# A change to a kernel

A Trainium2 kernel in raw Bass. Each change is traced through the code before it is run; then its result is given, and at the end why.

## The inputs

From the reference program:

~~~python
kernel_name = 'mk_gps_d1_gnn_r8_34b063'
~~~

The reference program's inputs, by name, type and shape:

~~~text
x: float32 [6250, 256]
src: int32 [206250]
dst: int32 [206250]
L0_gnn_W: float32 [256, 256]
L0_gnn_b: float32 [256]
L0_mix_w_qkv: float32 [1536, 256]
L0_mix_w_out: float32 [256, 512]
L0_mix_b_out: float32 [256]
L0_ffn_gate_w: float32 [256, 8]
L0_ffn_gate_b: float32 [8]
L0_ffn_w1: float32 [8, 256, 1024]
L0_ffn_b1: float32 [8, 1024]
L0_ffn_w2: float32 [8, 1024, 256]
L0_ffn_b2: float32 [8, 256]
~~~

## The kernel

This version passes the check below. Parts that the changes do not touch are left out, as marked.

~~~python
import concourse.bass as bass
import numpy as np
from concourse import mybir
from contextlib import ExitStack
# ... lines 5 to 10 stand in the diff
AX = mybir.AxisListType
P = 128
N = 6250
D = 256
DC = D // P
E = 206250
NB = -(-N // P)
NPAD = NB * P
LAST = N - (NB - 1) * P
EP = -(-E // P)
TAIL = E - (P - 1) * EP
HT = 16
NBE = NB + NB % 2
LOW = 64
HIGH = NPAD // LOW
HS = -(-EP // HT)
NT = HS * HT
HBUF = 4
HFIRST = 11
HLEAD = 2
# ... lines 31 to 43 left out
XMAX = E // SLOT + 1
H = 8
DH = 64
INNER = H * DH
IC = INNER // P
NE = 8
FF = 1024
FC = FF // P
# ... lines 52 to 54 left out
CLAST = CAP - (CT - 1) * P
CEVEN = -(-CAP // 2) * 2
HSCALE = 2048.0
TOKW = 2 * D
# ... lines 59 to 67 stand in the diff
G_PAIR, G_FIRST = 5, 3
EB = 7
assert NB % EB == 0
KSTEP = 256.0
# ... lines 72 to 80 left out
def build(nc, x, src, dst, gnn_w, gnn_b, w_qkv, w_out, b_out, gate_w, gate_b, w1, b1, w2, b2, out):
    ctx = ExitStack()
    def sb(name, shape, dt=F32):
        return ctx.enter_context(nc.sbuf_tensor(name, shape, dt))
    def sem(name):
        return ctx.enter_context(nc.semaphore(name))
# ... lines 87 to 92 left out
    def room(stack, name, shape, dt=F32):
        return stack.enter_context(nc.sbuf_tensor(name, shape, dt, side="right"))
    reg_a = room(early, "reg_a", [P, NB * D])
    reg_c = room(early, "reg_c", [P, 8800])
    reg_e = room(early, "reg_e", [P, 4416])
# ... lines 98 to 100 left out
    w1_hi, w1_lo = (room(ctx, f"w1_{n}", [P, DC, FF], F32R) for n in ("hi", "lo"))
    w2_hi, w2_lo = (room(ctx, f"w2_{n}", [P, FC, D], F32R) for n in ("hi", "lo"))
    xT_hi, xT_lo = (room(ctx, f"xT_{n}", [P, DC, CROWS], F32R) for n in ("hi", "lo"))
    y_fine, y_nan = (room(ctx, f"y_{n}", [P, D], I32) for n in ("fine", "nan"))
    reg_b = sb("reg_b", [P, NB * D])
    reg_d = sb("reg_d", [P, 3328])
    xn_all = reg_a[:, 0:NB * D].rearrange("p (t d) -> p t d", t=NB)
# ... lines 108 to 115 left out
    WN = DC * FF
    h_all = reg_b[:, :].bitcast(F16).rearrange("p (t d) -> p t d", t=NB)
    w1_raw = reg_b[:, 0:WN].rearrange("p (c f) -> p c f", c=DC)
    w2_raw = reg_b[:, WN:2 * WN].rearrange("p (f d) -> p f d", f=FC)
    GXN = CT * TOKW
# ... lines 121 to 130 stand in the diff
    head_lo = head_oh[:, 0:P * 16].rearrange("p (t v) -> p t v", t=16)
    head_eq, head_lt = (head_oh[:, (P + k * NBE) * 16:(P + (k + 1) * NBE) * 16].rearrange("p (t v) -> p t v", t=16)
                        for k in range(2))
    src_raw = reg_c[:, 0:NT].bitcast(I32)
# ... lines 135 to 137 left out
    assert 2 * NT <= HBUF * (LOW + HIGH) * HT // 2
    oh_lo, oh_hi = [], []
    for _ in range(HBUF):
# ... lines 141 to 171 left out
    wkv_nat = reg_e[:, 0:2048].rearrange("p (c d) -> p c d", c=8)
    wkv_f = reg_e[:, 0:2048].rearrange("p (c e) -> p c e", c=DC)
    wout_nat = reg_e[:, 2048:3072].rearrange("p (c d) -> p c d", c=DC)
    b1_nat = reg_e[0:NE * FC, 3072:3200]
    kv_mean = reg_e[:, 3200:3232]
    sq = reg_e[:, 0:2048].rearrange("p (m d) -> p m d", m=2)
    k_sb = reg_e[:, 2048:3072].rearrange("p (m d) -> p m d", m=2)
    v_sb = reg_e[:, 3072:4096].rearrange("p (m d) -> p m d", m=2)
    r_sb = reg_e[:, 0:1024].rearrange("p (c d) -> p c d", c=IC)
    bd_sb = reg_e[:, 2048:2560].rearrange("p (c d) -> p c d", c=IC)
# ... lines 182 to 188 stand in the diff
    tiny = reg_e[:, 4096:4416]
    iota_v = sb("iota_v", [P, P], F16)
    iota_h = sb("iota_h", [P, 2 * NB], F16)
    iota_k = sb("iota_k", [P, SLOT])
    ident = sb("ident", [P, P])
# ... lines 194 to 200 stand in the diff
    iota_64 = sb("iota_64", [P, NE * CT])
    rev_8 = sb("rev_8", [P, NE])
    node_0 = sb("node_0", [P, NB])
    node_1 = sb("node_1", [P, NB])
# ... lines 205 to 213 left out
    more_at = sb("more_at", [1, 64], I32)
# ... lines 215 to 218 left out
    deg = sb("deg", [P, NB])
    deg_sd = sb("deg_sd", [P, NB])
    deg_rs = sb("deg_rs", [P, NB])
    wkv_hl = reg_w[:, 0:2048].bitcast(F16).rearrange("p (l c e) -> p l c e", l=2, c=DC)
    wq, woutT = (reg_w[:, k:k + 1024].rearrange("p (c d) -> p c d", c=IC) for k in (2048, 3072))
    mix_hl = sb("mix_hl", [P, 2, DC, D], F16)
    norm_bc, gnn_b_bc = sb("norm_bc", [P, D]), sb("gnn_b_bc", [P, D])
    mix_bc, b_out_bc = sb("mix_bc", [P, D]), sb("b_out_bc", [P, D])
    gate_w_sb = sb("gate_w_sb", [P, DC, NE])
# ... lines 228 to 234 left out
    gw_hl = x_t[:, :, :].rearrange("p m d -> p (m d)").bitcast(F16).rearrange("p (l c d) -> p l c d", l=2, c=DC)
    hist_sb = sb("hist_sb", [LOW, HIGH])
# ... lines 237 to 245 left out
    def small(n=1):
        a = next(names)
        for _ in range(n - 1):
# ... lines 249 to 252 left out
    f_ss, f_nr, f_nc, f_rn, f_sd2, f_rstd = (small(2) for _ in range(6))
    f_bn = [small(6) for _ in range(2)]
    f_mv = small(4).rearrange("p (m s) -> p m s", s=2)
    r_log, r_diff, r_eq, r_exp, r_cum = (small(2 * NE).rearrange("p (m e) -> p m e", m=2) for _ in range(5))
    r_hot = small(NE).bitcast(F16).rearrange("p (m e) -> p m e", m=2)
    r_top, r_first, r_sum, r_prb, r_pos, r_drop, r_base, r_place, r_low, r_high = (small(2) for _ in range(10))
    r_slot, r_low_i, r_high_i = (small(2).bitcast(I32) for _ in range(3))
# ... lines 260 to 262 left out
    bank = [ctx.enter_context(nc.psum_tensor(f"bank{k}", [P, 512], F32)) for k in range(8)]
    kv_ps = (bank[1:3], bank[5:7])
    dots_ps = bank[3]
    kvT_ps = bank[4]
    hw_ps = bank[0][:, 0:D]
    hist_ps = bank[7][0:LOW, 0:HIGH]
    deg_ps = bank[7][:, 128:128 + NB]
    head_ps, end_ps = bank[0][:, 0:NB], bank[7][:, 192:192 + NB]
    degT_ps, more_ps = bank[7][0:NB, 256:384], bank[7][0:1, 384:384 + NB]
# ... lines 272 to 278 stand in the diff
    mix_ps = bank[7][:, :].rearrange("p (m d) -> p m d", m=2)
    r_ps, m_ps, mix_n2 = (bank[1], bank[7]), bank[7], bank[7][:, 0:D]
    gate_ps = bank[7][:, 0:2 * NE].rearrange("p (m e) -> p m e", m=2)
    total_ps = bank[7][:, 0:NE]
    cum_ps = bank[4][:, 384:384 + 2 * NE].rearrange("p (m e) -> p m e", m=2)
# ... lines 284 to 288 left out
    edge_set, end_ready, degin_set, degT_ready, more_set, more_ready, more_out = (
        sem(n) for n in ("edge_set", "end_ready", "degin_set", "degT_ready", "more_set", "more_ready", "more_out"))
    slots_in, key_int, key_mask = sem("slots_in"), sem("key_int"), sem("key_mask")
    in_rt, rin_set = sem("in_rt"), sem("rin_set")
    hi_set, hi16_set, hist_out, deg_ready = sem("hi_set"), sem("hi16_set"), sem("hist_out"), sem("deg_ready")
    wT_ready, wT_out = sem("wT_ready"), sem("wT_out")
    hot_ready, hot_used, hist_done = sem("hot_ready"), sem("hot_used"), sem("hist_done")
    deg_set, deg_rt, deg_ok = sem("deg_set"), sem("deg_rt"), sem("deg_ok")
    ln_act, ln_var, ln_rec, ln_bias, xn_set = (sem(n) for n in ("ln_act", "ln_var", "ln_rec", "ln_bias", "xn_set"))
    edge_pool = sem("edge_pool")
    h_hi, h_lo, h_pool = sem("h_hi"), sem("h_lo"), sem("h_pool")
    dve_pre, b_in, gw_in = sem("dve_pre"), sem("b_in"), sem("gw_in")
    xnT_set, hw_ready, hw_out = sem("xnT_set"), sem("hw_ready"), sem("hw_out")
    passed, base_set, kv_v = sem("passed"), sem("base_set"), sem("kv_v")
    key_set, key_ready, key_out, tiles_set, tile_ready, tile_out = (
        sem(n) for n in ("key_set", "key_ready", "key_out", "tiles_set", "tile_ready", "tile_out"))
# ... lines 305 to 309 left out
    kv_ready, kv_sq, k_out, kv_dve, kv_root, v_out, dots_done = (
        sem(n) for n in ("kv_ready", "kv_sq", "k_out", "kv_dve", "kv_root", "v_out", "dots_done"))
    bd_zero = sem("bd_zero")
    wkv_prep, mix_prep = sem("wkv_prep"), sem("mix_prep")
    WKV = {n: i + 1 for i, n in enumerate((
        "mean_set", "sq_set", "n2_ready", "norm_set", "norm_rt", "unit_set", "unit_hi", "wkv_set"))}
    MIX = {n: i + 1 for i, n in enumerate((
        "bd_set", "r_ready", "r_out", "m_ready", "m_out", "mix_sq_set", "mix_n2_ready", "mix_max", "mix_rt", "mix_unit",
# ... lines 318 to 338 left out
    def main_phase(eng, gnn, prepare, first, second, tail):
        for b in range(3):
            gnn(b, b % 2, lambda place: prepare(b, place))
        def pair(q):
            gnn(q * 2 + 3, 1, lambda place: first(q, place))
            gnn(q * 2 + 4, 0, lambda place: second(q, place))
        pair(0)
        with eng.Fori(1, NQ - 2) as q:
# ... lines 347 to 358 stand in the diff
        return isinstance(q, int) and q == 0
    def fixed(b, n):
        return isinstance(b, int) and b == n
    def blocks_of(q):
        return 1 if isinstance(q, int) and q == NQ else 2
    def apart(eng):
        eng.sem_inc(passed, 1)
    def more_rounds(eng, b, work):
        first = eng.value_load(more_at[0:1, ds(b, 1)], min_val=0, max_val=XMAX)
        last = eng.value_load(more_at[0:1, ds(b + 1, 1)], min_val=0, max_val=XMAX)
        with eng.If(first < last):
            with eng.Fori(first, last) as r:
                work(r)
    def sum_part(s):
# ... lines 373 to 381 stand in the diff
        with eng.Fori(1, NE // 2 - 1) as i:
            for k in range(2):
                expert(i * 2 + k, k, True)
        expert(NE - 2, 0, True)
        expert(NE - 1, 1, False)
    def filled(e, eng):
        return eng.value_load(tokens[0:1, ds(e, 1)], min_val=0, max_val=N)
    def if_filled(eng, count, g, work, signals, also=None):
# ... lines 390 to 392 left out
        with eng.If(count > GROUPS[g][0] * P):
            work()
        with eng.Else():
            for signal, before, n in signals:
                eng.wait_ge(signal, before)
                eng.sem_inc(signal, n)
            if also:
                also()
    def columns(g):
        t0, n = GROUPS[g]
        return slice(t0 * P, min((t0 + n) * P, CEVEN))
# ... lines 404 to 410 left out
    def _(sp):
# ... lines 412 to 419 left out
        sp.dma_start(wkv_nat, wv[:, IC:3 * IC, :]).then_inc(wkv_in, 16)
        sp.dma_start(gw_f, gnn_w.rearrange("(c p) d -> p c d", p=P)).then_inc(gw_in, 16)
        for g, (t, n) in enumerate(XG):
# ... lines 423 to 425 left out
            sp.dma_start(xn_all[:, t:t + n, :],
                         x[t * P:(t + n) * P, :].rearrange("(t p) d -> p t d", p=P)).then_inc(x_in[g], 16)
        sp.dma_start(xn_all[0:LAST, NB - 1, :], x[(NB - 1) * P:N, :]).then_inc(x_in[3], 16)
# ... lines 429 to 432 left out
        sp.dma_start(wq[:, :, :], wv[:, 0:IC, :]).then_inc(w_in2, 16)
        sp.dma_start(gate_w_sb[:, :, :], gate_w.rearrange("(c p) d -> p c d", p=P)).then_inc(w_in2, 16)
        sp.dma_start(gnn_b_bc[:, :], gnn_b.rearrange("(a d) -> a d", a=1).to_broadcast([P, D])).then_inc(b_in, 16)
        sp.dma_start(b_out_bc[:, :], b_out.rearrange("(a d) -> a d", a=1).to_broadcast([P, D])).then_inc(b_in, 16)
        sp.dma_start(gate_b_bc[:, :], gate_b.rearrange("(a d) -> a d", a=1).to_broadcast([P, NE])).then_inc(b_in, 16)
        def pair_rows(rows, q):
            first, n = q * (2 * P), 2 * P
            if blocks_of(q) == 1:
                n = LAST if rows is x or rows is out else P
            rows = rows[ds(first, n), :]
# ... lines 443 to 495 left out
    def _(pool):
        g = nc.gpsimd
        g.memset(src_raw[:, TAIL:NT], NPAD - 1).then_inc(pads_set, 1)
        g.memset(xn_all[:, NB - 1, :], 0.0).then_inc(pads_set, 1)
# ... lines 500 to 534 left out
        g.memset(ones[:, :], 1.0).then_inc(consts, 1)
# ... lines 536 to 548 left out
        def pace():
            q, i = divmod(n_paced[0], G_PAIR)
            if i == 0:
                pool.wait_ge(hot_used, HBUF + HFIRST - 1 + HBUF * q)
# ... lines 553 to 555 left out
        def rows_of(b0):
            for b in range(b0, b0 + EB):
                if b0:
                    pace()
                g.indirect_dma_start(out=dst_rows[:, b, :].bitcast(I32), out_offset=None, in_=dst_table,
                                     in_offset=bass.IndirectOffsetOnAxis(ap=row_i[:, b:b + 1], axis=0)
                                     ).then_inc(rows_in[b0 // EB % 2], 16)
        def starts_of(b0):
            at = slice(b0, b0 + EB)
            pool.wait_ge(rows_in[b0 // EB % 2], 16 * EB * (b0 // EB // 2 + 1))
# ... lines 566 to 569 left out
            while n > 1:
                half = n - n // 2
# ... lines 572 to 575 left out
            g.tensor_copy(edge_i[:, at], edge_0[:, at]).then_inc(edge_set, 1)
        def slots_of(b0):
            pool.wait_ge(edge_set, b0 // EB + 1)
# ... lines 579 to 611 left out
        def block_keys(b, k):
            pool.wait_ge(key_int, b + 1)
            apart(pool)
            g.tensor_copy(key_deg[:, :], deg_k[:, ds(b, 1)])
            g.tensor_copy(key_t[k][:, :, :], key_i).then_inc(key_mask, 1)
            pool.wait_ge(key_mask, b * 2 + 1)
            apart(pool)
            g.tensor_scalar(key_off[:, :], iota_k[:, :], key_deg[:, :], 0.0, ALU.subtract, ALU.max).then_inc(key_mask, 1)
            pool.wait_ge(key_mask, b * 2 + 2)
            apart(pool)
            g.tensor_tensor(key_t[k][:, 0, :], key_t[k][:, 0, :], key_off, ALU.add).then_inc(key_set, 1)
        def h_part(tiles):
            for t in tiles:
# ... lines 625 to 627 left out
                g.tensor_tensor(h_all[:, t, D:2 * D], left, h_all[:, t, 0:D], ALU.subtract).then_inc(h_pool, 1)
                if t > H_POOL[0]:
                    pool.wait_ge(h_pool, t - H_POOL[0])
        pool.wait_ge(degin_set, 3)
        block_keys(0, 0)
        pool.wait_ge(deg_ok, 1)
        pool.wait_ge(hw_out, H_POOL[-1] + 1)
# ... lines 635 to 637 left out
        pool.wait_ge(end_ready, 1)
        pool.wait_ge(more_out, 1)
# ... lines 640 to 647 left out
        def first(q):
# ... lines 649 to 667 left out
        pool.wait_ge(b_in, 48)
# ... lines 669 to 735 left out
    def _(act):
        a = nc.scalar
        act.sem_inc(tile_out, len(tile_ps))
# ... lines 739 to 742 left out
        a.activation(hi16, hi_i.unsqueeze(2).to_broadcast([P, NT, 2]), ACT.Copy).then_inc(hi16_set, 1)
        def weights_out(n):
            act.wait_ge(wT_ready, max(n + 1, 4))
            ps = wT_ps[n]
            if n < 4:
                ins = a.activation(wkv_f[:, :, 2 * n * P:(2 * n + 2) * P].rearrange("p c (m e) -> p m c e", m=2),
                                   ps[:, :].rearrange("p (m c e) -> p m c e", m=2, c=DC), ACT.Copy)
            elif n < 6:
                ins = a.activation(woutT[:, :, (n - 4) * P:(n - 3) * P], ps[:, :].rearrange("p (c d) -> p c d", c=IC),
                                   ACT.Copy)
            else:
                ins = a.activation(b1_cols[:, :], ps[:, 0:NE * FC], ACT.Copy)
            ins.then_inc(wT_out, 1)
        def node_rows(t):
            return xn_all[:, ds(t, 1), :].rearrange("p a d -> p (a d)")
        def ln_means(q):
            for m in range(blocks_of(q)):
                ins = a.activation(ln_junk[m], node_rows(q * 2 + m), ACT.Copy, scale=-1.0 / D, accum_out=ln_nm[:, m:m + 1])
            ins.then_inc(ln_act, 1)
        def ln_vars(q):
# ... lines 763 to 770 left out
            a.activation(ln_sd[:, 0:w], ln_sq[:, 0:w], ACT.Sqrt, bias=eps[:, :], scale=1.0 / D).then_inc(ln_var, 1)
        def ln_rows(q):
            act.wait_ge(ln_bias, q + 1)
            if not fixed(q, 0):
                act.wait_ge(kvT_ready, q)
            apart(act)
            for m in range(blocks_of(q)):
                ins = a.activation(xn_t[:, m, :], node_rows(q * 2 + m), ACT.Identity, bias=ln_nb[:, m:m + 1],
                                   scale=ln_rs[:, m:m + 1])
            ins.then_inc(xn_set, 1)
        def high_T(q):
# ... lines 782 to 784 left out
            a.activation(xnT_t[:, 0, 0:w, :], kvT_ps[:, 0:w * D].rearrange("p (m d) -> p m d", m=w), ACT.Copy,
                         scale=HSCALE).then_inc(kvT_out, 1)
        def kv_squares(q, m):
            act.wait_ge(kv_ready, q * 4 + 2 * m + 1)
            a.activation(sq[:, m, 0:INNER], kv_ps[m][0][:, :], ACT.Square, scale=HSCALE ** -2)
            act.wait_ge(kv_ready, q * 4 + 2 * m + 2)
            a.activation(sq[:, m, INNER:2 * INNER], kv_ps[m][1][:, :], ACT.Square, scale=HSCALE ** -2
                         ).then_inc(kv_sq, 1)
            a.activation(k_sb[:, m, :], kv_ps[m][0][:, :], ACT.Copy, scale=HSCALE ** -2).then_inc(k_out, 1)
            act.wait_ge(hw_ready, q * 2 + m + 1)
            apart(act)
            a.activation(node_rows(q * 2 + m), hw_ps, ACT.Copy).then_inc(hw_out, 1)
        def kv_roots(q, m):
            act.wait_ge(kv_dve, q * 2 + m + 1)
            at = slice(m * 2 * H, (m + 1) * 2 * H)
            a.activation(kv_sd[:, at], kv_var[:, at], ACT.Sqrt, scale=1.0 / DH).then_inc(kv_root, 1)
# ... lines 801 to 804 left out
        def key_evac(b, k):
            act.wait_ge(key_ready, b + 1)
            a.activation(kT[k], twice(key_ps), ACT.Copy).then_inc(key_out, 1)
        def kv_pair(q):
            nxt, stat = after(q, 1), after(q, 2)
            kv_squares(q, 0)
            if nxt is not None:
                ln_rows(nxt)
# ... lines 813 to 823 stand in the diff
        def roots():
            act.wait_ge(deg_set, 1)
# ... lines 826 to 838 stand in the diff
                weights_out(n)
            act.wait_ge(x_in[0], 16)
            ln_means(0)
            ln_vars(0)
            act.wait_ge(gw_in, 16)
            act.wait_ge(wkv_prep, WKV["mean_set"])
            a.activation(wkv_sq, wkv_f, ACT.Square)
            a.activation(gw_sq, gw_f, ACT.Square).then_inc(wkv_prep, 1)
# ... lines 847 to 853 left out
            for n in range(4, 7):
                weights_out(n)
            act.wait_ge(wkv_prep, WKV["unit_set"])
            a.activation(wkv_hl[:, 0], wkv_f, ACT.Copy, scale=HSCALE)
# ... lines 858 to 868 stand in the diff
        def half_out(b, k):
            act.wait_ge(agg_out, b + 1)
            act.wait_ge(agg_done, b + 1)
            apart(act)
            a.activation(agg_lo[:, k, :], agg_ps[k][:, D:2 * D], ACT.Copy, scale=rin[:, ds(b, 1)]).then_inc(agg_half, 1)
        def more(b, k):
            def work(r):
                act.wait_ge(x_keyT, r + 1)
                apart(act)
                a.activation(x_kT, twice(key_ps), ACT.Copy).then_inc(x_keyT_out, 1)
                for s in range(SLOTS):
                    act.wait_ge(x_tile, r * SLOTS + s + 1)
                    apart(act)
# ... lines 882 to 887 stand in the diff
                act.wait_ge(tile_ready, b * SLOTS + s + 1)
                apart(act)
                tile_evac(k, s, s % len(tile_ps)).then_inc(tile_out, 1)
                if s == 0 and not last_block(b):
                    key_evac(b + 1, 1 - k)
                if fin:
                    fin(s)
# ... lines 895 to 901 stand in the diff
                                       ACT.Copy, scale=1.0 / N)
                ins.then_inc(mix_prep, 1)
            if (b, s) == (1, 3):
                act.wait_ge(mix_prep, MIX["m_ready"])
                a.activation(mix_f.rearrange("p c d -> p (c d)"), m_ps[:, :], ACT.Copy).then_inc(mix_prep, 1)
            if (b, s) == (2, 1):
                act.wait_ge(mix_prep, MIX["mix_max"])
                a.activation(mix_bc[:, :], mix_bc[:, :], ACT.Sqrt).then_inc(mix_prep, 1)
            if (b, s) == (2, 8):
                act.wait_ge(mix_prep, MIX["mix_unit"])
                a.activation(mix_hl[:, 0], mix_f, ACT.Copy, scale=HSCALE).then_inc(mix_prep, 1)
        def first(q, s):
            w = blocks_of(q)
            if s == 8:
                act.wait_ge(fin_scaled, q * 2 + 2)
                a.activation(relu_h[:, 0:w, :], g_s[:, 0:w, :], ACT.Relu).then_inc(fin_relu, 1)
            if s == 9:
                act.wait_ge(fin_relu, q + 1)
                for m in range(w):
                    ins = a.activation(sq_junk[m], relu_h[:, m, :], ACT.Square, accum_out=f_ss[:, m:m + 1])
# ... lines 922 to 925 left out
        def second(q, s):
# ... lines 927 to 930 left out
            if s == 9:
                act.wait_ge(fin_xn2T, q + 1)
                a.activation(xn2T[:, 0:w, :], tp_ps[:, 0:w * D].rearrange("p (m d) -> p m d", m=w), ACT.Copy
# ... lines 934 to 937 left out
        def tail():
# ... lines 939 to 941 left out
            for q in (NQ - 1, NQ):
                for s in range(SLOTS):
                    first(q, s)
                for s in range(SLOTS):
                    second(q, s)
        main_phase(act, gnn, prepare, first, second, tail)
        def high_w1(e):
            act.wait_ge(w1_in, (e + 1) * 16)
            a.activation(w1_hi[:, :, :], w1_raw, ACT.Copy).then_inc(w1_hi_set, 1)
        def high_w2(e):
            act.wait_ge(w2_in, (e + 1) * 16)
            a.activation(w2_hi[:, :, :], w2_raw, ACT.Copy).then_inc(w2_hi_set, 1)
        def high_rows(e, ps):
            for p in ps:
                act.wait_ge(xT_ready, e * XG2 + p + 1)
                a.activation(xT_hi[:, :, p * 2 * P:(p + 1) * 2 * P],
                             bank[XB + p % 2][:, :].rearrange("p (c n) -> p c n", c=DC), ACT.Copy).then_inc(xT_hi_set, 1)
# ... lines 959 to 965 left out
        def expert(e, k, more):
            count = filled(e, act)
            def hidden(g):
                at = columns(g)
                w = at.stop - at.start
                for f in range(FC):
# ... lines 972 to 975 left out
                    a.activation(hid_full[f % 2][:, 0:w], bank[f % 4][:, 0:w], ACT.Relu,
                                 bias=b1_cols[:, ds(e * FC + f, 1)]).then_inc(hid_full_set, 1)
                    act.wait_ge(hid_full_set, n + 5)
                    a.activation(hid_hi[:, f, at], hid_full[f % 2][:, 0:w], ACT.Copy).then_inc(hid_hi_set, 1)
            def scale(g):
# ... lines 981 to 1001 left out
    def _(pe):
# ... lines 1003 to 1007 left out
        pe.sem_inc(hot_used, HBUF)
# ... lines 1009 to 1025 left out
        def hist(s, k, last=False):
            pe.wait_ge(hot_ready, s + 1)
            for t in range(HT):
                ins = t_.matmul(hist_ps, oh_lo[k][:, t, :], oh_hi[k][:, t, :], start=False,
                                stop=last and t == HT - 1)
            ins.then_inc(hist_done if last else hot_used, 1)
        def column_norms():
# ... lines 1033 to 1035 left out
            for h in range(2):
                for c in range(DC):
                    t_.matmul(wkv_n2[h][:, :], ones[:, :], wkv_sq[:, c, h * INNER:(h + 1) * INNER], start=(c == 0),
                              stop=(c == DC - 1))
            for c in range(DC):
                ins = t_.matmul(gw_n2, ones[:, :], gw_sq[:, c, :], start=(c == 0), stop=(c == DC - 1))
            ins.then_inc(wkv_prep, 1)
        def early_steps():
            pe.wait_ge(consts, 3)
            t_.matmul(hist_ps, zeros16[:, 0:LOW], zeros16[:, 0:HIGH], start=True, stop=False)
# ... lines 1046 to 1055 left out
            for s in range(HFIRST):
                hist(s, s % HBUF)
# ... lines 1058 to 1065 left out
                if s == 8:
                    pe.wait_ge(wkv_prep, WKV["norm_set"])
                    t_.matmul(dots_ps[:, :], zeros16[:, 0:P], zeros16[:, 0:512], start=True, stop=False
                              ).then_inc(dots_done, 2)
            pe.wait_ge(wkv_prep, WKV["wkv_set"])
            pe.wait_ge(wT_out, 7)
        def tiles_T(q):
            w = blocks_of(q)
            pe.wait_ge(xn_set, q + 1)
            if fixed(q, NQ):
# ... lines 1076 to 1080 left out
        def thirds(out_ps, m, right):
            for n, (lx, lw) in enumerate(HALVES):
                for c in range(DC):
                    ins = t_.matmul(out_ps, xnT_t[:, lx, m, c * P:(c + 1) * P], right(lw, c), start=(n + c == 0),
                                    stop=(n == 2 and c == DC - 1))
            return ins
        def kv_rows(q, m):
# ... lines 1088 to 1091 left out
            if not (fixed(q, 0) and m == 0):
                pe.wait_ge(hw_out, q * 2 + m)
            thirds(hw_ps, m, lambda l, c: gw_hl[:, l, c, :]).then_inc(hw_ready, 1)
        def kv_sums(q, m):
            pe.wait_ge(k_out, q * 2 + m + 1)
            pe.wait_ge(v_out, q * 2 + m + 1)
            for c in range(IC):
                ins = t_.matmul(dots_ps[:, c * P:(c + 1) * P], v_sb[:, m, c * P:(c + 1) * P],
                                k_sb[:, m, c * P:(c + 1) * P], start=False, stop=(fixed(q, NQ) and c == IC - 1))
            ins.then_inc(dots_done, 1)
        def kv_pair(q, beside):
            kv_rows(q, 0)
            if not fixed(q, 0):
                kv_sums(q - 1, 1)
            beside(0)
            if not fixed(q, NQ):
                kv_rows(q, 1)
                tiles_T(q + 1)
                beside(1)
            kv_sums(q, 0)
            beside(2)
            beside(3)
# ... lines 1114 to 1121 stand in the diff
            ins.then_inc(deg_ready, 1)
            pe.wait_ge(edge_set, NB // EB)
            t_.matmul(end_ps, next_row, edge_0[:, 0:NB], start=True, stop=False)
            t_.matmul(end_ps, next_col, edge_0[:, 1:NB + 1], start=False, stop=True).then_inc(end_ready, 1)
        def keys_T(lo, hi):
            for w, of in enumerate((lo, hi)):
                for half in range(2):
                    ins = t_.matmul(key_ps[half * 64:half * 64 + 64, w, :], of, ident16[:, half * 64:half * 64 + 64],
                                    start=True, stop=True)
            return ins
        def block_keys(b, k):
            pe.wait_ge(key_set, b + 1)
# ... lines 1134 to 1159 stand in the diff
                        ins = t_.matmul(m_ps[:, d * D:(d + 1) * D], wq[:, c, d * P:(d + 1) * P], r_sb[:, c, :],
                                        start=(c == 0), stop=(c == IC - 1))
                ins.then_inc(mix_prep, 1)
            if (b, s) == (1, 10):
                pe.wait_ge(mix_prep, MIX["mix_sq_set"])
                for c in range(DC):
                    ins = t_.matmul(mix_n2, ones[:, :], mix_sq[:, c, :], start=(c == 0), stop=(c == DC - 1))
                ins.then_inc(mix_prep, 1)
        def build(c, s, bk):
            for i in range(GROUP):
                ins = t_.matmul(tile_ps[bk][:, i * 2 * NB:(i + 1) * 2 * NB], lo_ring[c][:, s % CG * GROUP + i, :],
                                hi_ring[c][:, s % CG * GROUP + i, :], start=True, stop=True)
            return ins
        def sum_up(k, parts, first=False):
            for h in parts:
                ins = t_.matmul(agg_ps[k][:, :], AT[k][:, h, :], h_all[:, h, :], start=(first and h == 0), stop=False)
            return ins
        def more(b, k):
            def work(r):
                pe.wait_ge(x_key, r + 1)
                pe.wait_ge(key_out, NB if fixed(b, NB - 1) or fixed(b, NB - 2) else b + 3)
                apart(pe)
                keys_T(x_keys[:, 0, :], x_keys[:, 1, :]).then_inc(x_keyT, 1)
                pe.wait_ge(tile_out, NB * SLOTS + len(tile_ps) if fixed(b, NB - 1) else b * SLOTS + (2 * SLOTS + len(tile_ps)))
# ... lines 1184 to 1195 left out
        def gnn(b, k, fin):
            for s in range(SLOTS):
                if s % CG == 0:
                    pe.wait_ge(tiles_set, b * CHUNKS + (s // CG + 1))
                pe.wait_ge(tile_out, b * SLOTS + (s + 1))
                apart(pe)
                build(s // CG, s, s % len(tile_ps)).then_inc(tile_ready, 1)
                if s == 0 and not last_block(b):
                    if k == 0:
                        fin(-1)
                    block_keys(b + 1, 1 - k)
                if not fixed(b, 0) and sum_part(s):
                    if s == 1:
                        pe.wait_ge(tile_out, b * SLOTS + len(tile_ps))
# ... lines 1210 to 1215 stand in the diff
                more(b - 1, 1 - k)
        def first(q, s):
            w = blocks_of(q)
# ... lines 1219 to 1222 left out
            if s == 4:
                if fixed(q, 0):
                    pe.wait_ge(mix_prep, MIX["mix_set"])
# ... lines 1226 to 1231 left out
        def second(q, s):
# ... lines 1233 to 1240 left out
            if s == 11:
                pe.wait_ge(fin_xn2T_out, q + 1)
                for m in range(w):
                    for c in range(DC):
                        ins = t_.matmul(gate_ps[:, m, :], xn2T[:, m, c * P:(c + 1) * P], gate_w_sb[:, c, :],
                                        start=(c == 0), stop=(c == DC - 1))
# ... lines 1247 to 1262 left out
        def tail():
            for s in range(5):
                first(NQ - 1, s)
            pe.wait_ge(tile_out, NB * SLOTS + len(tile_ps))
# ... lines 1267 to 1269 left out
            for s in range(5, SLOTS):
                first(NQ - 1, s)
            for s in range(SLOTS):
                second(NQ - 1, s)
            for s in range(SLOTS):
                first(NQ, s)
# ... lines 1276 to 1281 left out
        main_phase(pe, gnn, prepare, first, second, tail)
        def rows_T(e, k, ps):
            for p in ps:
                if fixed(e, 0):
# ... lines 1286 to 1290 left out
                for i in range(2):
                    for c in range(DC):
# ... lines 1293 to 1333 left out
    def _(dve):
        v_ = nc.vector
# ... lines 1336 to 1343 left out
        v_.memset(more_at[:, :], 0).then_inc(base_set, 1)
# ... lines 1345 to 1370 left out
        def early_steps():
            groups = wkv_f.rearrange("p c (h d) -> p (c h) d", d=DH)
            wkv_heads = wkv_f.rearrange("p c (h d) -> p c h d", d=DH)
            for s in range(HFIRST + HLEAD):
# ... lines 1375 to 1379 left out
                if s == 1:
                    dve.wait_ge(wT_out, 4)
                    link(v_.tensor_reduce(out=kv_mean, in_=groups, op=ALU.add, axis=AX.X))
                    link(v_.tensor_scalar(kv_mean, kv_mean, 1.0 / DH, None, ALU.mult))
                    v_.tensor_tensor(groups, groups, kv_mean.unsqueeze(2).to_broadcast([P, 2 * DC * H, DH]),
                                     ALU.subtract).then_inc(wkv_prep, 1)
                    ln_scale(0)
                if s == 4:
                    dve.wait_ge(wkv_prep, WKV["n2_ready"])
                    for h in range(2):
                        ins = v_.tensor_reduce(out=kv_max[:, h * H:(h + 1) * H],
                                               in_=wkv_n2[h][:, :].rearrange("p (h d) -> p h d", d=DH), op=ALU.max,
# ... lines 1392 to 1395 left out
                if s == 5:
                    dve.wait_ge(wkv_prep, WKV["norm_rt"])
                    v_.reciprocal(kv_inv, kv_sd[:, 0:2 * H])
                    v_.reciprocal(kv_eps, kv_max)
                    link(v_.reciprocal(gw_inv, norm_bc[:, :]))
                    v_.tensor_scalar(kv_eps, kv_eps, EPS * DH, None, ALU.mult)
                    v_.tensor_tensor(wkv_heads, wkv_heads,
                                     kv_inv.unsqueeze(1).unsqueeze(3).to_broadcast([P, DC, 2 * H, DH]), ALU.mult)
                    v_.tensor_tensor(gw_f, gw_f, gw_inv.unsqueeze(1).to_broadcast([P, DC, D]), ALU.mult
# ... lines 1405 to 1407 left out
                if s == 7:
                    dve.wait_ge(wkv_prep, WKV["unit_hi"])
                    v_.scalar_tensor_tensor(wkv_hl[:, 1], wkv_f, HSCALE, wkv_hl[:, 0], ALU.mult, ALU.subtract)
                    v_.scalar_tensor_tensor(gw_hl[:, 1], gw_f, HSCALE, gw_hl[:, 0], ALU.mult, ALU.subtract
                                            ).then_inc(wkv_prep, 1)
        def ln_scale(q):
            w = blocks_of(q)
            dve.wait_ge(ln_var, q + 1)
            v_.reciprocal(ln_rs[:, 0:w], ln_sd[:, 0:w]).then_inc(ln_rec, 1)
# ... lines 1417 to 1423 left out
        def variances(q, m):
            at = slice(m * 2 * H, (m + 1) * 2 * H)
            dve.wait_ge(kv_sq, q * 2 + m + 1)
            v_.tensor_reduce(out=kv_var[:, at], in_=sq[:, m, :].rearrange("p (g d) -> p g d", d=DH), op=ALU.add,
# ... lines 1428 to 1430 left out
        def scaled_v(q, m):
            at = slice(m * 2 * H, (m + 1) * 2 * H)
            dve.wait_ge(kv_root, q * 2 + m + 1)
            v_.reciprocal(kv_rs[:, at], kv_sd[:, at]).then_inc(kv_v, 1)
# ... lines 1435 to 1439 left out
            dve.wait_ge(dots_done, q * 2 + m + 1)
            v_.tensor_tensor(v_sb[:, m, :].rearrange("p (h d) -> p h d", d=DH),
                             kv_ps[m][1][:, :].rearrange("p (h d) -> p h d", d=DH),
                             sc.unsqueeze(2).to_broadcast([P, H, DH]), ALU.mult).then_inc(v_out, 1)
        def kv_pair(q, beside):
            if not fixed(q, NQ):
# ... lines 1446 to 1450 left out
            if not fixed(q, NQ):
                variances(q, 1)
                low_T(q + 1)
                beside(2)
                scaled_v(q, 1)
# ... lines 1456 to 1465 stand in the diff
            v_.tensor_scalar(rin[:, :], deg_in[:, :], 1.0, None, ALU.max).then_inc(degin_set, 1)
            v_.tensor_scalar(deg_k[:, :], deg_in[:, :], KSTEP, -KSTEP / 2, ALU.mult, ALU.add).then_inc(degin_set, 1)
        def key_halves(b):
            apart(dve)
            src_b = slot_src[:, ds(b, 1), :].rearrange("p a j -> p (a j)")
            v_.tensor_scalar(key_i[:, 0, :], src_b, P - 1, None, ALU.bitwise_and)
            v_.tensor_scalar(key_i[:, 1, :], src_b, 7, None, ALU.logical_shift_right).then_inc(key_int, 1)
        def rounds():
            dve.wait_ge(degT_ready, 1)
            link(v_.tensor_reduce(out=most[:, :], in_=degT_ps, op=ALU.max, axis=AX.X))
# ... lines 1476 to 1490 stand in the diff
            key_halves(0)
            dve.wait_ge(base_set, 4)
            dve.wait_ge(consts, 19)
            dve.wait_ge(deg_ok, 1)
        def chunk(k, c, ring):
            g0 = c * CHUNK
            marks(lo_ring[ring], iota_v[:, :], kT[k][:, 0, g0:g0 + CHUNK, :], ALU.is_equal)
# ... lines 1498 to 1531 stand in the diff
            dve.wait_ge(agg_half, b + 1)
            apart(dve)
            v_.scalar_tensor_tensor(agg_s[:, k, :], agg_ps[k][:, 0:D], rin[:, ds(b, 1)], agg_lo[:, k, :],
# ... lines 1535 to 1559 left out
        def gnn(b, k, fin):
            for c in range(CHUNKS):
                if c == 0:
                    if not fixed(b, 0):
                        dve.wait_ge(tile_ready, b * SLOTS)
                    chunk(k, CHUNKS - 1, RING - 1).then_inc(tiles_set, 1)
                elif not fixed(b, NB - 1):
# ... lines 1567 to 1569 left out
                    chunk(1 - k, c - 1, c - 1).then_inc(tiles_set, 1)
                if c == 0 and not fixed(b, 0) and not fixed(b, 1):
                    agg_evac(b - 2, k)
                if c == 1 and not fixed(b, NB - 1) and not fixed(b, NB - 2):
                    dve.wait_ge(key_set, b + 2)
                    key_halves(b + 2)
                fin(c)
            if not fixed(b, 0):
# ... lines 1578 to 1583 left out
        def prepare(b, c):
            if (b, c) == (1, 1):
                dve.wait_ge(mix_prep, MIX["m_out"])
                v_.tensor_tensor(mix_sq, mix_f, mix_f, ALU.mult).then_inc(mix_prep, 1)
            if (b, c) == (1, 3):
                dve.wait_ge(mix_prep, MIX["mix_n2_ready"])
                v_.tensor_scalar(mix_bc[:, :], mix_n2, TINY, None, ALU.max).then_inc(mix_prep, 1)
            if (b, c) == (2, 1):
                dve.wait_ge(mix_prep, MIX["mix_rt"])
                link(v_.reciprocal(mix_inv, mix_bc[:, :]))
                v_.tensor_scalar(mix_bc[:, :], mix_bc[:, :], HSCALE ** -2, None, ALU.mult)
                v_.tensor_tensor(mix_f, mix_f, mix_inv.unsqueeze(1).to_broadcast([P, DC, D]), ALU.mult
                                 ).then_inc(mix_prep, 1)
            if (b, c) == (2, 3):
                dve.wait_ge(mix_prep, MIX["mix_hi"])
                v_.scalar_tensor_tensor(mix_hl[:, 1], mix_f, HSCALE, mix_hl[:, 0], ALU.mult, ALU.subtract
                                        ).then_inc(mix_prep, 1)
        def first(q, c):
# ... lines 1602 to 1737 left out
        def expert(e, k, more):
            count = filled(e, dve)
            def low_hidden(g):
                at = columns(g)
                for f in range(FC):
# ... lines 1743 to 1745 left out
                    if g == 0 and f in (1, 3):
                        half = slice((f // 2) * (FC // 2), (f // 2 + 1) * (FC // 2))
# ... lines 1748 to 1811 left out
~~~

## The check

Each version is built for the chip and then run in the instruction-level simulator with its race detector on. The run must end, and the outputs must be finite and agree with the reference within bounds. A version can fail by a data race, a semaphore race, a deadlock, NaN or inf, wrong values, a read of memory that it has not written, or a refusal by the build. The simulator fills memory that was never written with NaN and refuses most reads of bytes that still belong to an earlier tile.

## Change 1, to the kernel above

~~~diff
--- before.py
+++ after.py
@@ -5,6 +5,7 @@
 F32 = mybir.dt.float32
 F32R = mybir.dt.float32r
 F16 = mybir.dt.float16
+BF16 = mybir.dt.bfloat16
 I32 = mybir.dt.int32
 ALU = mybir.AluOpType
 ACT = mybir.ActivationFunctionType
@@ -59,9 +60,11 @@
 NQ = NB // 2
 EPS = 1e-5
 KV_C = 22
-H_LATE = {KV_C: (*range(24, 37),), KV_C + 1: (*range(37, 40), *range(10)), NQ: (10, 11, *range(40, NB))}
+H_LATE = {KV_C: (*range(24, 36),), KV_C + 1: (*range(36, 40), *range(9)), NQ: (9, 10, 11, *range(40, NB))}
 H_POOL = range(12, 24)
 N_LATE = sum(len(t) for t in H_LATE.values())
+H_TILES = 3
+N_TILES = N_LATE - len(H_LATE[NQ]) + H_TILES
 assert HFIRST + HBUF * KV_C + HLEAD == HS and KV_C + 2 == NQ
 assert sorted((*H_POOL, *(t for ts in H_LATE.values() for t in ts))) == [*range(NB)]
 assert all(t < 2 * q + 2 for q, ts in H_LATE.items() for t in ts)
@@ -121,10 +124,11 @@
     gx = [reg_b[:, 2 * WN + k * GXN:2 * WN + (k + 1) * GXN].rearrange("p (c d) -> p c d", c=CT) for k in range(2)]
     dst_rows = reg_b[:, 0:NB * ROW].rearrange("p (b j) -> p b j", b=NB)
     o = NB * ROW
-    wkv_sq = reg_b[:, o:o + 2048].rearrange("p (c e) -> p c e", c=DC)
+    wkv_sq = reg_b[:, o:o + 1024].bitcast(BF16).rearrange("p (c e) -> p c e", c=DC)
     o += 2048
     g = o + (P + 2 * NBE) * 8
-    gw_f, gw_sq = (reg_b[:, g + k * 512:g + (k + 1) * 512].rearrange("p (c d) -> p c d", c=DC) for k in range(2))
+    gw_f = reg_b[:, g:g + 512].rearrange("p (c d) -> p c d", c=DC)
+    gw_sq = reg_b[:, g + 512:g + 768].bitcast(BF16).rearrange("p (c d) -> p c d", c=DC)
     gw_inv = reg_b[:, g + 1024:g + 1024 + D]
     assert g + 1024 + D <= NB * D
     head_oh = reg_b[0:SP_, o:g].bitcast(F16)
@@ -182,7 +186,7 @@
     agg_s, g_s, relu_h, mixed = (reg_e[:, k * 2 * D:(k + 1) * 2 * D].rearrange("p (m d) -> p m d", m=2)
                                   for k in range(4))
     tok_t = reg_e[:, 2048:2048 + 2 * TOKW].rearrange("p (m d) -> p m d", m=2)
-    mix_f, mix_sq = relu_h, mixed
+    mix_f, mix_sq = relu_h, reg_e[:, 1536:1792].bitcast(BF16).rearrange("p (c d) -> p c d", c=DC)
     mix_inv = reg_e[:, 2560:2560 + D]
     xn2T = reg_e[:, 3072:3584].rearrange("p (m d) -> p m d", m=2)
     sq_junk = [reg_e[:, 3584 + k * D:3584 + (k + 1) * D] for k in range(2)]
@@ -194,7 +198,7 @@
     ident16 = sb("ident16", [P, P], F16)
     utri = sb("utri", [P, P])
     utri16, ones16 = sb("utri16", [P, P], F16), sb("ones16", [P, P], F16)
-    ones = sb("ones", [P, P])
+    ones = sb("ones", [P, P], BF16)
     zeros16 = sb("zeros16", [1, 512], F16)
     zeros32 = sb("zeros32", [P, D])
     iota_128 = sb("iota_128", [P, P])
@@ -272,7 +276,7 @@
     wkv_n2, gw_n2 = bank[1:3], bank[3][:, 0:D]
     wT_ps = (*bank[1:7], bank[4])
     agg_ps = bank[0:2]
-    tile_ps = [bank[k] for k in (2, 3, 5, 6)]
+    tile_ps = [bank[k] for k in (2, 5, 6, 3)]
     key_ps = bank[4][:, 0:2 * TILES].rearrange("p (w t) -> p w t", w=2)
     inv_ps = bank[4][:, 256:256 + 2 * NE * CT]
     tp_ps = bank[7]
@@ -347,12 +351,11 @@
             pair(q)
         pair(NQ - 2)
         tail()
-    def kv_phase(eng, early_steps, pair, after_hist, late_pair):
+    def kv_phase(eng, early_steps, pair, late_pair):
         early_steps()
         pair(0)
         with eng.Fori(1, KV_C) as i:
             pair(i)
-        after_hist()
         for i in range(KV_C, NQ + 1):
             late_pair(i)
     def first_pair(q):
@@ -373,9 +376,10 @@
         return range((s - 1) * NB // (SLOTS - 1), s * NB // (SLOTS - 1)) if s else range(0)
     def last_block(b):
         return fixed(b, NB - 1)
-    def h_tiles(q):
+    def h_tiles(q, half):
         first = sum(len(t) for p, t in H_LATE.items() if p < q)
-        return [(first + j, t) for j, t in enumerate(H_LATE[q])]
+        cut = H_TILES if q == NQ else len(H_LATE[q]) // 2
+        return [(first + j, t) for j, t in enumerate(H_LATE[q]) if (j >= cut) == half]
     def each_expert(eng, expert):
         for k in range(2):
             expert(k, k, True)
@@ -813,11 +817,15 @@
             kv_roots(q, 0)
             if stat is not None:
                 ln_means(stat)
+            if fixed(q, NQ - 1):
+                h_high(q, 0)
             if nxt is not None:
                 kv_squares(q, 1)
                 if fixed(q, NQ - 1):
                     key_evac(0, 0)
                 high_T(nxt)
+                if fixed(q, KV_C):
+                    roots()
                 kv_roots(q, 1)
             if stat is not None:
                 ln_vars(stat)
@@ -826,13 +834,18 @@
             a.activation(deg_sd[:, :], deg[:, :], ACT.Sqrt, scale=HSCALE ** 2).then_inc(deg_rt, 1)
             act.wait_ge(degin_set, 2)
             a.activation(in_sd[:, :], rin[:, :], ACT.Sqrt, scale=HSCALE ** 2).then_inc(in_rt, 1)
-            act.wait_ge(deg_ok, 1)
-            act.wait_ge(edge_set, NB // EB)
+        def h_high(q, half):
+            for _, t in h_tiles(q, half):
+                act.wait_ge(hw_out, t + 1)
+                a.activation(h_all[:, t, 0:D], xn_all[:, t, :], ACT.Copy, scale=deg_rs[:, t:t + 1]).then_inc(h_hi, 1)
         def late_pair(q):
             kv_pair(q)
-            for _, t in h_tiles(q):
-                act.wait_ge(hw_out, t + 1)
-                a.activation(h_all[:, t, 0:D], xn_all[:, t, :], ACT.Copy, scale=deg_rs[:, t:t + 1]).then_inc(h_hi, 1)
+            if q == KV_C:
+                act.wait_ge(deg_ok, 1)
+                act.wait_ge(edge_set, NB // EB)
+            if q != NQ - 1:
+                h_high(q, 0)
+            h_high(q, 1)
         def early_steps():
             act.wait_ge(consts, 6)
             for n in range(4):
@@ -858,11 +871,9 @@
             a.activation(gw_hl[:, 0], gw_f, ACT.Copy, scale=HSCALE).then_inc(wkv_prep, 1)
             for g in range(1, 4):
                 act.wait_ge(x_in[g], 16)
-        kv_phase(act, early_steps, kv_pair, roots, late_pair)
-        act.wait_ge(h_lo, N_LATE)
-        act.wait_ge(h_pool, len(H_POOL))
-        act.wait_ge(more_out, 1)
-        act.wait_ge(rin_set, 1)
+        kv_phase(act, early_steps, kv_pair, late_pair)
+        act.wait_ge(h_lo, N_TILES)
+        act.wait_ge(h_pool, 1)
         def tile_evac(k, s, bk):
             return a.activation(AT[k].rearrange("p h (w t) -> p h w t", w=2)[:, :, :, s * GROUP:(s + 1) * GROUP],
                                 tile_ps[bk][:, 0:GROUP * 2 * NB].rearrange("p (t w h) -> p h w t", w=2, t=GROUP), ACT.Copy)
@@ -882,6 +893,10 @@
                     tile_evac(k, s, 0).then_inc(x_tile_out, 1)
             more_rounds(act, b, work)
         def gnn(b, k, fin):
+            if fixed(b, 1):
+                act.wait_ge(h_pool, len(H_POOL))
+                act.wait_ge(more_out, 1)
+                act.wait_ge(rin_set, 1)
             if not fixed(b, 0) and not fixed(b, 1):
                 half_out(b - 2, k)
             for s in range(SLOTS):
@@ -895,7 +910,7 @@
             if not fixed(b, 0):
                 more(b - 1, 1 - k)
         def prepare(b, s):
-            if (b, s) == (0, 6):
+            if (b, s) == (0, 9):
                 act.wait_ge(mix_prep, MIX["r_ready"])
                 for m in range(2):
                     ins = a.activation(r_sb[:, 2 * m:2 * m + 2, :].rearrange("p c d -> p (c d)"), r_ps[m][:, :],
@@ -1114,8 +1129,6 @@
         def hist_pair(q):
             kv_pair(q, lambda k: hist(q * HBUF + (HFIRST + k), (HFIRST + k) % HBUF))
         def degrees():
-            for s in range(HS - HLEAD, HS):
-                hist(s, s % HBUF, s == HS - 1)
             pe.wait_ge(hist_out, 1)
             for half, move in enumerate((ident[0:LOW, :], up_64)):
                 ins = t_.matmul(deg_ps, move, hist_sb[:, half:HIGH:2], start=(half == 0), stop=(half == 1))
@@ -1134,26 +1147,32 @@
             keys_T(key_t[k][:, 0, :], key_t[k][:, 1, :]).then_inc(key_ready, 1)
         def late_pair(q):
             def beside(k):
-                if (q, k) == (KV_C, 2):
+                if (q, k) == (KV_C, 0):
+                    for s in range(HS - HLEAD, HS):
+                        hist(s, s % HBUF, s == HS - 1)
+                if (q, k) == (KV_C, 1):
+                    degrees()
+                if (q, k) == (NQ - 1, 0):
+                    block_keys(0, 0)
+                if (q, k) == (NQ - 1, 1):
                     pe.wait_ge(degin_set, 1)
                     t_.transpose(degT_ps, deg_in[:, :], ident[:, :]).then_inc(degT_ready, 1)
-                if (q, k) == (NQ - 1, 0):
-                    block_keys(0, 0)
-                if (q, k) == (NQ - 1, 3):
+                if (q, k) == (NQ, 3):
                     pe.wait_ge(more_set, 1)
                     t_.matmul(more_ps, more_r[:, :], utri[0:NB, 0:NB], start=True, stop=True).then_inc(more_ready, 1)
             kv_pair(q, beside)
-        kv_phase(pe, early_steps, hist_pair, degrees, late_pair)
+        kv_phase(pe, early_steps, hist_pair, late_pair)
         pe.wait_ge(w_in2, 16)
-        pe.wait_ge(mix_prep, MIX["bd_set"])
-        pe.wait_ge(more_out, 1)
         def prepare(b, s):
             if (b, s) == (0, 2):
+                pe.wait_ge(mix_prep, MIX["bd_set"])
+            if (b, s) == (0, 5):
                 for c in range(IC):
                     ins = t_.matmul(r_ps[c // 2][:, c % 2 * D:(c % 2 + 1) * D], bd_sb[:, c, :], woutT[:, c, :],
                                     start=True, stop=True)
                 ins.then_inc(mix_prep, 1)
-            if (b, s) == (0, 8):
+            if (b, s) == (0, 12):
+                pe.wait_ge(more_out, 1)
                 pe.wait_ge(mix_prep, MIX["r_out"])
                 for d in range(DC):
                     for c in range(IC):
@@ -1210,6 +1229,9 @@
                         apart(pe)
                         pe.wait_ge(agg_out, b)
                         apart(pe)
+                        if fixed(b, 1):
+                            pe.wait_ge(h_lo, N_LATE)
+                            pe.wait_ge(h_pool, len(H_POOL))
                     sum_up(1 - k, sum_part(s), True)
                 fin(s)
             if not fixed(b, 0):
@@ -1456,10 +1478,11 @@
                 beside(3)
         def hist_pair(q):
             kv_pair(q, lambda k: hot(q * HBUF + (HFIRST + HLEAD + k), (HFIRST + HLEAD + k) % HBUF))
-        def block_ends():
+        def block_iota():
             v_.tensor_copy(iota_h[0:64, :], iota_v[0:64, 0:2 * NB])
             v_.tensor_scalar(iota_h[64:P, :], iota_v[64:P, 0:2 * NB], -float(NB), None, ALU.add
                              ).then_inc(base_set, 1)
+        def block_ends():
             dve.wait_ge(end_ready, 1)
             v_.tensor_tensor(deg_in[:, :], end_ps, edge_0[:, 0:NB], ALU.subtract).then_inc(degin_set, 1)
             dve.wait_ge(degin_set, 1)
@@ -1476,15 +1499,22 @@
             link(v_.tensor_scalar(most_i[:, :], most[:, :], float(SLOT - 1), None, ALU.add))
             link(v_.tensor_scalar(most_i[:, :], most_i[:, :], SLOT.bit_length() - 1, None, ALU.logical_shift_right))
             v_.tensor_scalar(more_r[:, :], most_i[:, :], -1.0, 0.0, ALU.add, ALU.max).then_inc(more_set, 1)
-        def degrees():
-            dve.wait_ge(hist_done, 1)
-            v_.tensor_copy(hist_sb[:, :], hist_ps).then_inc(hist_out, 1)
-            dve.wait_ge(deg_ready, 1)
-            dve.wait_ge(end_ready, 1)
-            v_.tensor_scalar(deg[:, :], deg_ps, 1.0, None, ALU.max).then_inc(deg_set, 1)
-            dve.wait_ge(deg_rt, 1)
-            v_.reciprocal(deg_rs[:, :], deg_sd[:, :]).then_inc(deg_ok, 1)
-            block_ends()
+        def degrees(k):
+            if k == 0:
+                dve.wait_ge(hist_done, 1)
+                v_.tensor_copy(hist_sb[:, :], hist_ps).then_inc(hist_out, 1)
+            if k == 1:
+                block_iota()
+            if k == 2:
+                dve.wait_ge(deg_ready, 1)
+                dve.wait_ge(end_ready, 1)
+                v_.tensor_scalar(deg[:, :], deg_ps, 1.0, None, ALU.max).then_inc(deg_set, 1)
+                block_ends()
+            if k == 3:
+                dve.wait_ge(deg_rt, 1)
+                v_.reciprocal(deg_rs[:, :], deg_sd[:, :]).then_inc(deg_ok, 1)
+                keys_begin()
+        def keys_begin():
             dve.wait_ge(in_rt, 1)
             v_.reciprocal(rin[:, :], in_sd[:, :]).then_inc(rin_set, 1)
             dve.wait_ge(slots_in, 16 * NB)
@@ -1498,34 +1528,46 @@
             return marks(hi_ring[ring], iota_h[:, :], kT[k][:, 1, g0:g0 + CHUNK, :], ALU.is_equal)
         def late_pair(q):
             def beside(k):
+                if q == KV_C:
+                    degrees(k)
+                if q == NQ - 1 and k == 1:
+                    h_low(q, 0)
                 if q == NQ:
                     if k == 0:
                         dve.wait_ge(key_out, 1)
                     chunk(0, k, k).then_inc(tiles_set, 1)
             kv_pair(q, beside)
-            for n, t in h_tiles(q):
+            if q == KV_C:
+                h_low(q, 0)
+                dve.wait_ge(key_set, 1)
+                key_halves(1)
+            if q < NQ:
+                h_low(q, 1)
+            if q == NQ - 1:
+                rounds()
+            if q == NQ:
+                h_low(q, 0)
+                mix_input()
+                dve.wait_ge(more_ready, 1)
+                v_.tensor_copy(more_at[0:1, 1:NB + 1], more_ps).then_inc(more_out, 1)
+                chunk(0, 2, 2).then_inc(tiles_set, 1)
+                h_low(q, 1)
+        def h_low(q, half):
+            for n, t in h_tiles(q, half):
                 dve.wait_ge(h_hi, n + 1)
                 v_.scalar_tensor_tensor(h_all[:, t, D:2 * D], xn_all[:, t, :], deg_rs[:, t:t + 1], h_all[:, t, 0:D],
                                         ALU.mult, ALU.subtract).then_inc(h_lo, 1)
-            if q == KV_C:
-                rounds()
-            if q == NQ - 1:
-                dve.wait_ge(key_set, 1)
-                key_halves(1)
-                dve.wait_ge(more_ready, 1)
-                v_.tensor_copy(more_at[0:1, 1:NB + 1], more_ps).then_inc(more_out, 1)
-        kv_phase(dve, early_steps, hist_pair, degrees, late_pair)
-        chunk(0, 2, 2).then_inc(tiles_set, 1)
-        dve.wait_ge(dots_done, NB + 2)
-        v_.memset(bd_sb, 0.0).then_inc(bd_zero, 1)
-        dve.wait_ge(bd_zero, 1)
-        for half in range(2):
-            r = slice(half * DH, (half + 1) * DH)
-            ins = v_.tensor_copy(bd_sb[r, :, r], dots_ps[r, :].rearrange("p (c d) -> p c d", c=IC)[:, :, r])
-        ins.then_inc(mix_prep, 1)
+        def mix_input():
+            dve.wait_ge(dots_done, NB + 2)
+            v_.memset(bd_sb, 0.0).then_inc(bd_zero, 1)
+            dve.wait_ge(bd_zero, 1)
+            for half in range(2):
+                r = slice(half * DH, (half + 1) * DH)
+                ins = v_.tensor_copy(bd_sb[r, :, r], dots_ps[r, :].rearrange("p (c d) -> p c d", c=IC)[:, :, r])
+            ins.then_inc(mix_prep, 1)
+        kv_phase(dve, early_steps, hist_pair, late_pair)
+        dve.wait_ge(b_in, 48)
         dve.wait_ge(more_out, 1)
-        dve.wait_ge(b_in, 48)
-        dve.wait_ge(h_lo, N_LATE)
         def agg_evac(b, k):
             if not fixed(b, 0) and not fixed(b, 1):
                 dve.wait_ge(fin_scaled, b - k)
~~~

### Trace

1. Hunks in order.
   - BF16 is defined. H_LATE is regrouped; H_TILES and N_TILES are added.
   - wkv_sq, gw_sq, mix_sq and ones become bf16.
   - tile_ps order changes from banks 2,3,5,6 to 2,5,6,3.
   - kv_phase loses after_hist, and h_tiles takes a half.
   - ACT: h_high is split, roots moves into pair KV_C, and the waits before the main phase shrink, some moving to gnn(1). r_out moves to (0,9).
   - PE: the last hist steps and degrees move inside the pairs, and degT and more_ps move to later pairs. The r matmuls move to (0,5) and m to (0,12), with the more_out wait. h_lo and h_pool waits appear in gnn(1).
   - DVE: degrees is split over four places, key_halves(1) moves to KV_C, and rounds, mix_input and more_at move.

2. Constants. NB = 49, NQ = 24, KV_C = 22, HS = 11+88+2 = 101. H_LATE is 22: 24..35 (12 tiles); 23: 36..39 and 0..8 (13); 24: 9,10,11 and 40..48 (12). With H_POOL 12..23 that is 12+13+12+12 = 49, so the assert on coverage holds. The bound t < 2q+2 gives 35<46, 39<48, 48<50. N_LATE = 37 and N_TILES = 37-12+3 = 28.

3. bf16 operands. `wkv_sq` has 2*1024 bf16 = 1024 words, `gw_sq` and `mix_sq` 512 bf16 = 256 words each; all lie inside their old ranges. mix_sq at 1536:1792 misses r_sb (0:1024) and mix_f (1024:1536). ACT and DVE write them to SBUF, and PE multiplies bf16 `ones` by bf16 squares into fp32 PSUM. Every printed matmul with `ones` has a bf16 partner. Could precision break? The norms serve as a scale: `kv_inv` and `kv_eps` come from the same kv_max, and mix_bc is kept alongside mix_inv, so a rounded norm mostly cancels. This closes on the printed uses.

4. Last hist steps. DVE hist pairs reach s = 21*4+13+3 = 100, PE pairs reach 21*4+14 = 98, and PE at (22,0) runs 99 and 100. DVE degrees(0) waits hist_done and copies; PE (22,1) waits hist_out, edge_set 7, and writes deg_ps and end_ps. DVE degrees(2) waits deg_ready and end_ready, then reads them. Bank 7 stays ordered.

5. Does pair KV_C cycle? DVE beside(2) needs PE beside(1), which follows tiles_T(23); that needs ACT ln_rows(23), before roots in ACT order. ACT roots waits deg_set and degin_set 2, both from DVE beside(2). DVE scaled_v(22,1) needs kv_root from ACT after roots, and comes after beside(2). DVE beside(3) then takes deg_rt and in_rt, which roots has given. Pool block_keys(0) needs degin_set 3 and key_int 1; DVE then waits key_set 1 and writes key_i for block 1. No cycle is seen in the printed lines.

6. h order. ACT issues h_hi in n order: 22 both halves, 23 half 0 inside the pair, half 1 after, then 24. DVE consumes `h_hi, n + 1` in the same order. At q = 23 half 0 is tiles 36..39,0,1, whose hw_out values (at most 40) were reached by pair 22. ACT keeps deg_ok and edge_set 7 ahead of its first h_high, so dst_rows in reg_b is no longer needed. DVE's beside(1) at 23 waits on ACT work that follows kv_roots(23,0); the exact place of beside(1) in DVE's pair is not printed.

7. ACT enters gnn(0) with h_lo 28 and h_pool 1. If AT shares xn_all, an AT buffer of 49*128 fp16 is 3136 words, 12.25 tiles. AT[0] would span tiles 0..12: late tiles 0..8 and 9,10,11 are within the first 28, tile 12 is the first h_pool. AT[1] would span 12..24, and gnn(1) waits h_pool 12 first. The counts match that layout exactly; the AT lines are left out.

8. PE reads h_all first in gnn(1), s=1: sum_part(0) is empty, and at s=1 `pe.wait_ge(h_lo, N_LATE)` and h_pool 12 come before `sum_up`. ACT's rin and more_at reads are held by the gnn(1) waits; half_out starts only at b=2.

9. Bank 3 is dots_ps. Slots 0,1,2 build into banks 2,5,6, and slot 3 into bank 3. fin(2) calls prepare(0,2), which waits bd_set, raised by DVE's last copy out of dots_ps. So slot 3 follows the read. Banks 2, 5 and 6 were last read before k_out and v_out, which kv_sums awaited.

10. Bank 7: r_ps[1] is bank 7 and more_ps is bank7[0:1, 384:433]. DVE mix_input raises bd_set, then waits more_ready and copies more_ps. PE writes r_ps[1], columns 0:512, at (0,5), but its own more_out wait is at (0,12). Can the matmul meet that copy? tiles_set does not help: chunk 1 precedes mix_input, and slot 5 needs only 2. The Trainium skill calls same-bank access by two engines a collision.

11. Another path exists. At s=0 PE runs block_keys(1), `pe.wait_ge(key_set, b + 1)` with b=1, so key_set 2, which Pool raises in block_keys(1). Pool's printed order is block_keys(0,0), deg_ok, hw_out, then `pool.wait_ge(more_out, 1)`, then the left-out gnn body. DVE's `dve.wait_ge(key_set, b + 2)` in gnn(0) fits Pool doing block_keys(1) inside gnn(0). Then key_set 2 follows more_out, and slot 5 follows the copy. Lines 635 to 637 could hold that call earlier; that is not shown.

12. Does that path lock? more_out needs dots_done 51 (2+49) and more_ready from PE (24,3), which needs more_set from DVE rounds at the end of 23, which needs degT from PE (23,1). All precede gnn(0). r_out: ACT reads r at slot 9, PE m at slot 12 waits for it; PE reaching slot 12 needs tile_out 13, tiles 0..8. No cycle.

13. Forecast: no certain fault was found. The riskiest new access is the r matmul into bank 7 against the more_ps copy; it is closed by Pool's more_out wait ahead of key_set 2, as far as the printed lines place it. A pass is likelier than not, with a race there the main alternative.

Verdict before the run: it passes the check (chance of passing: 72 in 100).

### Result

The version failed with a data race.

~~~text
PsumBankConflict: PSUM bank conflict (core 0): PE WRITE(bank7) and the earlier DVE READ(bank7) both use PSUM bank 7, partitions 0-31, and nothing orders them: the earlier instruction is DVE instruction #606 and engine PE is only synchronized with DVE instructions through #605.
Prior Instruction I-14055 : DVE TensorCopy wait:S[more_ready]>=1 out=[dt.int32@more_at_set+1:[[64, 1], [1, 49]]] in=[dt.float32@bank7_set+384:[[512, 1], [1, 49]]]  update:S[more_out]++1
Current Instruction I-7072 :  PE Matmult out=[dt.float32@bank7_set:[[512, 128], [1, 256]]] in=[dt.float32@reg_w_set+3584:[[4096, 128], [1, 256]], dt.float32@reg_e_set+2304:[[4416, 128], [1, 128]]] start_tensor_calc=True stop_tensor_calc=True tile_size=(128, 128) tile_position=(0, 0) 
~~~

## Trying a fix

The earlier access is DVE #606, the TensorCopy of `more_ps` (bank 7, columns 384 to 432) that raises `more_out`. PE is only synchronized with DVE through #605. PE's Matmult writes bank 7, columns 0 to 255, from reg_e column 2304 = 2048 + 2 * 128: the product of `prepare(0, 5)` with c = 2, into `r_ps[1]`. `mix_input()` raises `bd_set` before that copy, so the wait at (0, 2) does not cover it. The change moved `pe.wait_ge(more_out, 1)` from before the main phase to (0, 12), seven slots after this write. Step 10 asked this; step 11 closed it with a Pool order that the run refutes. PE must wait for `more_out` before the r products. Slot 5 is the first such place, and `m_ps` at slot 12 is then covered too.

~~~diff
--- before.py
+++ after.py
@@ -1168,4 +1168,5 @@
                 pe.wait_ge(mix_prep, MIX["bd_set"])
             if (b, s) == (0, 5):
+                pe.wait_ge(more_out, 1)
                 for c in range(IC):
                     ins = t_.matmul(r_ps[c // 2][:, c % 2 * D:(c % 2 + 1) * D], bd_sb[:, c, :], woutT[:, c, :],
@@ -1173,5 +1174,4 @@
                 ins.then_inc(mix_prep, 1)
             if (b, s) == (0, 12):
-                pe.wait_ge(more_out, 1)
                 pe.wait_ge(mix_prep, MIX["r_out"])
                 for d in range(DC):
~~~

The copy's own increment now precedes every r product, so both bank 7 accesses are ordered. No cycle arises: DVE's copy needs `more_ready`, which PE raises in pair NQ, and `dots_done` at NB + 2, also before the main phase. The m products follow in PE's order, so the later wait is not needed. The remaining risk is a second fault that this early conflict hid, such as the reduced waits before AT is written or the bf16 norms. Chance of passing: 82 in 100.

The patched version passed the check.

The run confirms the order and shows no second fault; the patched version was not run on a chip. The patch cures the fault. It gives up the overlap with the `more_at` copy of the r matmuls and of what PE issues after them up to slot 8, where it waits for `tiles_set` 3. "Slot 5 is the first such place" is false: a wait at `(0, 2)` also precedes them, so slot 5 is the last. Placing that copy before `mix_input()`, untested, would let `bd_set` cover it.

## Why change 1 failed

The rule is that two engines may not touch one PSUM bank and quadrant unordered, even at different columns; the Trainium skill's PSUM page says it. Before the change, PE's wait ahead of its main phase protected these lines. So did `bd_set`, since DVE then raised it after the copy; the change moved the copy behind it.

On a chip the overlap would raise `PSUM_COLLISION` and can give the reader wrong data, here the `more_at` counts. How often the two would overlap: not run.

The trace in hindsight. Step 10 asked about the exact pair. Step 11 then dismissed it through `pe.wait_ge(key_set, b + 1)`, assuming that Pool raises `key_set` 2 after `pool.wait_ge(more_out, 1)`. No printed line places block 1's Pool call there, and step 13 rests its forecast on the same assumption.

The printed DVE code gives no support for it. In the change, DVE does `key_halves(1)` at the end of pair `KV_C`, long before `more_out`, and the old code put it before the `more_out` copy too. Apart from `key_mask`, which Pool raises itself, `block_keys` waits only `key_int`, so nothing inside it holds `key_set` 2 behind `more_out`. The run showed that this path gave no order.

Step 9 also needs its limit stated: `bd_set` covers the `dots_ps` reads, nothing later on DVE.

To carry over. When a wait that stood before a whole phase is moved to one later slot, list every access in between that touches the same bytes, or the same PSUM bank and quadrant, as the work that the wait covered. Between two engines, with no drain or barrier between the accesses, accept only an order that starts from an increment of that work itself, or of a later instruction that completes after it, and that reaches the access through printed waits.
